# A change to a kernel

A Trainium2 kernel in raw Bass. Each change is traced through the code before it is run; then its result is given, and at the end why.

## The inputs

From the reference program:

~~~python
kernel_name = 'mk_xattn_ffn_d2_seqx_r8_d7d098'
~~~

The reference program's inputs, by name, type and shape:

~~~text
x: float32 [8, 128, 512]
ctx_4096: float32 [8, 128, 512]
mask_1x1xSxS2_ff0: float32 [1, 1, 128, 128]
mask_BxSxS2_bk0: bool [8, 128, 128]
L0_xattn_Wq: float32 [4096, 512]
L0_xattn_Wk: float32 [1024, 512]
L0_xattn_Wv: float32 [1024, 512]
L0_xattn_Wo: float32 [512, 4096]
L0_xattn_q_norm_w: float32 [128]
L0_xattn_k_norm_w: float32 [128]
L0_ffn_A_w: float32 [512, 512]
L0_ffn_B_w: float32 [512, 512]
L0_ffn_Wq_w: float32 [16, 512]
L0_ffn_keys: float32 [64, 16]
L1_xattn_position_bias: float32 [32, 128, 128]
L1_xattn_ln_weight: float32 [512]
L1_xattn_w_q: float32 [4096, 512]
L1_xattn_w_k: float32 [4096, 512]
L1_xattn_w_v: float32 [4096, 512]
L1_xattn_w_out: float32 [512, 4096]
L1_ffn_w1: int32 [5504, 64]
L1_ffn_s1: float32 [11008]
L1_ffn_w2: int32 [5504, 64]
L1_ffn_s2: float32 [11008]
L1_ffn_w3: int32 [5504, 64]
L1_ffn_s3: float32 [11008]
~~~

## The kernel

This version passes the check below. Parts that the changes do not touch are left out, as marked.

~~~python
from contextlib import ExitStack
import concourse.bass as bass
from concourse import mybir
F32 = mybir.dt.float32
F32R = mybir.dt.float32r
I32 = mybir.dt.int32
U8 = mybir.dt.uint8
ALU = mybir.AluOpType
ACT = mybir.ActivationFunctionType
AX = mybir.AxisListType
P = 128
D = 512
KT = D // P
NB = 8
TOK = NB * P
HALF = TOK // 2
H = 32
KVH = 8
GH = H // KVH
GROUPS = H // GH
NE, RANK, RD = 64, 8, 16
HID = 1376
HT = -(-HID // P)
# ... lines 24 to 27 left out
class Chunks:
    def __init__(self, before, pattern, times=1):
# ... lines 30 to 41 left out
    def low(self, t, i):
# ... lines 43 to 50 left out
):
# ... lines 52 to 60 left out
    with ExitStack() as top:
# ... lines 62 to 139 left out
        with ExitStack() as s:
            pk = alloc(s, "pk", [P, 3, D], I32)
            ps = alloc(s, "ps", [P, 3, D])
            sh = alloc(s, "sh", [P, 3, D], I32)
            dq = alloc(s, "dq", [P, 3, D])
            w_g = alloc(s, "w_g", [P, 2, 2, D], F32R)
            w_u = alloc(s, "w_u", [P, 2, 2, D], F32R)
            w_d = alloc(s, "w_d", [P, 2, 2, D], F32R)
            h_t = alloc(s, "h_t", [P, 2, 2, TOK], F32R)
            sl = alloc(s, "sl", [P, 2, HALF])
            hf = alloc(s, "hf", [P, 2, HALF])
        bank = top.enter_context(nc.psum_tensor("bank", [P, 8, 512], F32))
# ... lines 152 to 157 left out
        ln_sems = [{n: sem(f"ln{i}_{n}") for n in ("stats", "aggr", "eps", "rstd", "nmr", "xn", "tr", "high", "low")} for i in range(4)]
# ... lines 159 to 175 left out
        pk_loaded = [sem(f"packed_loaded{i}") for i in range(3)]
        unpacked, scaled, f1_high, f1_low, ab_mm, silu_done, h_done, h_high, h_low, f1_mm, f1_added = (
            sem("f1_" + n) for n in ("unpacked", "scaled", "high", "low", "ab_mm", "silu", "h", "h_high", "h_low", "mm", "added"))
        stored = sem("stored")
        block = top.enter_context(nc.Block())
        def wait_low(eng, chunks, t, i):
            kind, n = chunks.low(t, i)
            eng.wait_ge(w_low_p if kind == "P" else w_low_d, n)
        def wait_lows(eng, chunks, t, first, last):
            for kind in "PD":
                own = [i for i in range(first, last + 1) if chunks.pattern[i] == kind]
                if own:
                    wait_low(eng, chunks, t, own[-1])
        def load(sp, chunks, t, i, src):
            r = i - RAW
            if isinstance(t, int) and chunks.c0 + t * chunks.n + r < 0:
                pass
            elif r >= 0:
                wait_low(sp, chunks, t, r)
            else:
                before, tb, ib = owner(chunks, t, r)
                wait_low(sp, before, tb, ib)
            sp.dma_start(raw[:, chunks.slot(i), :], src).then_inc(raw_loaded[chunks.slot(i)], 16)
        order = [kv_c, q0_c, l0_c, l0e_c, f0_c, l1_c, l1e_c]
        def owner(chunks, t, r):
            if not isinstance(t, int) or t > 0:
# ... lines 202 to 208 left out
            at = b.n * b.times + r
            return b, at // b.n, at % b.n
        def high(act, chunks, t, i, dst):
            act.wait_ge(raw_loaded[chunks.slot(i)], chunks.loaded(t, i))
            act.activation(dst, raw[:, chunks.slot(i), :], ACT.Copy).then_inc(w_high, 1)
        def low(eng, chunks, t, i, dst, dst_high):
            eng.wait_ge(w_high, chunks.high(t, i))
            eng.tensor_tensor(dst, raw[:, chunks.slot(i), :], dst_high.bitcast(F32), ALU.subtract).then_inc(
                w_low_p if chunks.pattern[i] == "P" else w_low_d, 1)
        def product(pe, dst, terms, first=True, final=True, before=None):
            n = len(terms)
            for k, ((lh, ll), (rh, rl)) in enumerate(terms):
                if before:
                    before(k)
                pe.matmul(dst, lh, rh, start=(first and k == 0), stop=False)
                pe.matmul(dst, lh, rl, start=False, stop=False)
                last = pe.matmul(dst, ll, rh, start=False, stop=(final and k == n - 1))
            return last
        def xn_tile(b):
            return [(xn_t[:, 0, kt, b * P:(b + 1) * P], xn_t[:, 1, kt, b * P:(b + 1) * P]) for kt in range(KT)]
        def xn_half(f):
            return [(xn_t[:, 0, kt, f * HALF:(f + 1) * HALF], xn_t[:, 1, kt, f * HALF:(f + 1) * HALF]) for kt in range(KT)]
        def ctx_tile(b):
            return [(wide[:, 0, kt, b * P:(b + 1) * P], wide[:, 1, kt, b * P:(b + 1) * P]) for kt in range(KT)]
# ... lines 233 to 238 left out
        def transposes(pe, dst, src):
            for k in range(4):
                last = pe.transpose(bank[:, dst, k * P:(k + 1) * P], src[:, k * P:(k + 1) * P], ident[:, :])
            return last
        LN_BANKS = ((4, 5), (6, 7), (2, 3), (2, 3))
        def ln_stats(dve, i, b):
            L = ln_sems[i]
# ... lines 246 to 251 left out
        def ln_rstd(pool, i, f):
            L = ln_sems[i]
            pool.wait_ge(L["eps"], f + 1)
            pool.tensor_tensor(rs[:, 4 * f:4 * f + 4], ve[:, 4 * f:4 * f + 4], minus_half[:, 0:4], ALU.pow).then_inc(L["rstd"], 1)
        def ln_nmr(dve, i, f):
            L = ln_sems[i]
            dve.wait_ge(L["rstd"], f + 1)
            dve.scalar_tensor_tensor(nmr[:, 4 * f:4 * f + 4], mv[:, 4 * f:4 * f + 4, 0], -1.0, rs[:, 4 * f:4 * f + 4],
                                     ALU.mult, ALU.mult).then_inc(L["nmr"], 1)
        def ln_apply(act, i, b):
            L = ln_sems[i]
            act.wait_ge(L["nmr"], b // 4 + 1)
            if b >= 2:
                act.wait_ge(L["tr"], b - 1)
            act.activation(xn[:, b % 2, :], x[:, b, :], ACT.Identity, bias=nmr[:, b:b + 1], scale=rs[:, b:b + 1]).then_inc(L["xn"], 1)
        def ln_transpose(pe, i, b, src=None, ready=None):
            L = ln_sems[i]
            pe.wait_ge(ready or L["xn"], b + 1)
            if b >= 2:
                pe.wait_ge(L["low"], b - 1)
            transposes(pe, LN_BANKS[i][b % 2], (src or xn)[:, b % 2, :]).then_inc(L["tr"], 1)
        def ln_high(act, i, b):
            L = ln_sems[i]
            act.wait_ge(L["tr"], b + 1)
            act.activation(xn_t[:, 0, :, b * P:(b + 1) * P], heads4(bank[:, LN_BANKS[i][b % 2], :]), ACT.Copy).then_inc(L["high"], 1)
        def ln_low(dve, i, b):
            L = ln_sems[i]
            dve.wait_ge(L["high"], b + 1)
            dve.tensor_tensor(xn_t[:, 1, :, b * P:(b + 1) * P], heads4(bank[:, LN_BANKS[i][b % 2], :]),
                              xn_t[:, 0, :, b * P:(b + 1) * P].bitcast(F32), ALU.subtract).then_inc(L["low"], 1)
        def kv_slot(m, part, kt):
            return (w_o0 if m % 2 == 0 else kv_w1)[:, part, kt, :]
# ... lines 284 to 287 left out
        def kv_dst(i, part):
            what, m, kt = kv_what(i)
            return wide[:, part, kt, m * HALF:(m + 1) * HALF] if what == "ctx" else kv_slot(m, part, kt)
        def kv_src(i):
            what, m, kt = kv_what(i)
            return ctx_t[m, kt] if what == "ctx" else (l0_k if m < 2 else l0_v)[m % 2, kt]
        def kv_free(eng, i):
            if i == 16:
                eng.wait_ge(kv_mm, 8)
            if i == 20:
                eng.wait_ge(kv_mm, 16)
        def wq_slot(par, part, kt):
            if isinstance(par, int):
                return wide[:, part, kt, par * D:(par + 1) * D]
            return wide[:, part, kt, bass.ds(par * D, D)]
        L0_ITEMS = [("q", 0, 0), ("o", 0, 1), ("o", 1, 1), ("o", 2, 2), ("o", 3, 2), ("q", 1, 3), ("q", 2, 4), ("q", 3, 5)]
        def l0_items(g, b, last):
            if last:
                return [(l0e_c, 0, k, "o", k) for k, bb in enumerate((1, 1, 2, 2)) if bb == b]
            return [(l0_c, g, k, what, piece) for k, (what, piece, bb) in enumerate(L0_ITEMS) if bb == b]
        def l0_dst(g, what, piece, part):
            return w_o0[:, part, piece, :] if what == "o" else wq_slot((g + 1) % 2, part, piece)
        def l0_free(eng, g, b, what, piece):
            first = isinstance(g, int) and g == 0
            if what == "o" and piece == 0:
                if first:
                    eng.wait_ge(kv_mm, 32)
                else:
                    eng.wait_ge(o_mm, 8 * g)
        def f0_dst(i, part):
# ... lines 318 to 325 left out
            if F0_X <= i < F0_Q:
                return wide[:, part, i - F0_X, 0:HALF]
            if F0_Y <= i < F0_Q1:
                return wide[:, part, i - F0_Y, HALF:TOK]
# ... lines 330 to 345 left out
        def f0_free(eng, i):
            if i == F0_A:
                eng.wait_ge(q_mm, 56)
            if i == F0_B:
                eng.wait_ge(q_mm, 64)
            if i == F0_K:
                eng.wait_ge(o_mm, 64)
            if i == F0_X:
                eng.wait_ge(z_mm, NB)
            if i == F0_Y:
                eng.wait_ge(f0_mm, NB)
        F0_EARLY = {3: (F0_R, F0_A), 4: (F0_A + 1, F0_A + 2), 5: (F0_A + 3,), 6: (F0_B, F0_B + 1), 7: (F0_B + 2, F0_B + 3)}
        def l1_items(g, j, last):
            if last:
                return [(l1e_c, 0, L1E[(j, w)], w) for w in "oqk" if (j, w) in L1E]
            return [(l1_c, g, 4 * j + k, w) for k, w in enumerate("oqkv")]
# ... lines 362 to 369 left out
        def l1_src(g, j, what):
            n = 4 * g + j
            if what == "v":
                return l1_v[bass.ds(g + 1, 1), j].rearrange("a p n -> (a p) n")
            w, k = {"q": (l1_q, n + 2), "k": (l1_k, n + 2), "o": (l1_o, n)}[what]
            return w[k] if isinstance(k, int) else w[bass.ds(k, 1)].rearrange("a p n -> (a p) n")
        def l1_free(eng, g, j, what):
            if what == "q":
                eng.wait_ge(k1_mm, 8 * g + 2 * j + 2)
            if what == "o" and not (isinstance(g, int) and g == 0 and j < 2):
                eng.wait_ge(o1_mm, 16 * g + 8 * (j // 2))
            if what == "v" and j == 0:
                eng.wait_ge(v1_mm, 8 * g + 8)
        def groups(eng, body):
            body(0, True, False)
# ... lines 385 to 390 stand in the diff
                load(sp, kv_c, 0, i, kv_src(i))
                if i == 11:
                    for b in range(NB):
                        sp.dma_start(x[:, b, :], x_in[b]).then_inc(x_loaded, 16)
            for i in range(4):
                load(sp, q0_c, 0, i, l0_q[0, i])
            def group(g, first, last):
                for b in range(NB):
                    for chunks, t, i, what, piece in l0_items(g, b, last):
                        if what == "o":
                            h = GH * g + piece
                            src = l0_o[h] if isinstance(h, int) else l0_o[bass.ds(h, 1)].rearrange("a p n -> (a p) n")
                        else:
                            src = l0_q[g + 1, piece] if isinstance(g, int) else l0_q[bass.ds(g + 1, 1), piece].rearrange("a p n -> (a p) n")
                        load(sp, chunks, t, i, src)
            groups(sp, group)
            for i in range(f0_c.n):
                load(sp, f0_c, 0, i, f0_src(i))
                if i == F0_K:
                    sp.wait_ge(o_mm, 64)
                    sp.dma_start(lnw[:, :], ln_w.partition_broadcast(P)).then_inc(lnw_loaded, 16)
            sp.wait_ge(ln_sems[2]["tr"], NB)
            for h in range(2):
                sp.dma_start(b_sb[:, h, :], bias[h]).then_inc(bias_loaded[h], 16)
            def group1(g, first, last):
                for j in range(GH):
                    for chunks, t, i, what in l1_items(g, j, last):
                        load(sp, chunks, t, i, l1_src(g, j, what))
                    if not (last and j >= 2):
                        n = 4 * g + j
                        src = bias[n + 2] if isinstance(n, int) else bias[bass.ds(n + 2, 1)].rearrange("a p n -> (a p) n")
                        sp.wait_ge(s1_biased, 2 * n + 2)
                        sp.dma_start(b_sb[:, j % 2, :], src).then_inc(bias_loaded[j % 2], 16)
# ... lines 424 to 435 stand in the diff
            sp.wait_ge(stored, 16 * NB)
        @block.gpsimd
        def _(pool):
            pool.memset(minus_half[:, :], -0.5).then_inc(ones_set, 1)
            pool.memset(ident[:, :], 0.0).then_inc(ident_set, 1)
            pool.wait_ge(ident_set, 1)
            pool.affine_select(out=ident[:, :], in_=ident[:, :], compare_op=ALU.not_equal, fill=1.0, base=0,
                               pattern=[[-1, P]], channel_multiplier=1).then_inc(ident_set, 1)
            pool.wait_ge(ones_set, 1)
            at = {0: range(0, 12), 1: range(12, 16), 9: range(16, 20), 17: range(20, 24)}
            for i in range(24):
                for c in at.get(i, ()):
                    if kv_c.pattern[c] == "P":
                        low(pool, kv_c, 0, c, kv_dst(c, 1), kv_dst(c, 0))
# ... lines 450 to 457 left out
            for c in range(4):
                if q0_c.pattern[c] == "P":
                    low(pool, q0_c, 0, c, wq_slot(0, 1, c), wq_slot(0, 0, c))
            def square(s, b):
                pool.wait_ge(q_out, s + 1)
                if not (isinstance(s, int) and s == 0):
                    pool.wait_ge(q_sum, s)
                pool.tensor_tensor(q_sq[:, :], q_raw[:, b % 2, :], q_raw[:, b % 2, :], ALU.mult).then_inc(q_squared, 1)
            def normalise(s, b):
                pool.wait_ge(q_eps, s + 1)
                if not (isinstance(s, int) and s == 0):
# ... lines 469 to 476 left out
            def group(g, first, last):
                for b in range(NB):
# ... lines 479 to 483 left out
                    for chunks, t, i, what, piece in l0_items(g, b, last):
                        if chunks.pattern[i] == "P":
                            low(pool, chunks, t, i, l0_dst(g, what, piece, 1), l0_dst(g, what, piece, 0))
                    if last:
                        for i in F0_EARLY.get(b, ()):
                            low(pool, f0_c, 0, i, f0_dst(i, 1), f0_dst(i, 0))
# ... lines 490 to 492 left out
            def low0(first, last):
                for i in range(first, last):
                    low(pool, f0_c, 0, i, f0_dst(i, 1), f0_dst(i, 0))
# ... lines 496 to 500 left out
            def residual(f):
                for b in range(4 * f, 4 * f + 4):
                    pool.wait_ge(ln_sems[2]["xn"], b + 1)
# ... lines 504 to 506 left out
            rms(0)
            ln_rstd(pool, 2, 1)
            residual(0)
            rms(1)
            low0(F0_Y, F0_Q1)
            residual(1)
            low0(F0_Q1, F0_N)
            def group1(g, first, last):
                for j in range(GH):
# ... lines 516 to 532 stand in the diff
                             (shr[:, :], shift_r), (keys[:, :], f0_keys)):
                act.dma_start(dst, src).then_inc(small_loaded, 16)
            def kv_high(i):
                kv_free(act, i)
                high(act, kv_c, 0, i, kv_dst(i, 0))
            for i in range(12):
                kv_high(i)
            ahead = {1: range(12, 16), 9: range(16, 20), 17: range(20, 24)}
            for i in range(32):
# ... lines 542 to 545 left out
                if m < 2:
                    if i >= 4:
                        act.wait_ge(kt_mm, i - 3)
                    act.activation(k_raw[:, i % 4, :], bank[:, i % 2, :], ACT.Copy)
# ... lines 550 to 552 left out
                else:
                    act.activation(v0[:, b, (m - 2) * D:(m - 1) * D], bank[:, i % 2, :], ACT.Copy).then_inc(kv_out, 1)
                if 20 <= i < 20 + NB:
                    ln_apply(act, 0, i - 20)
                if 22 <= i < 22 + NB:
                    ln_high(act, 0, i - 22)
# ... lines 559 to 562 left out
            def q_evac(s, b):
                act.wait_ge(q_mm, s + 1)
                if not (isinstance(s, int) and s < 2):
                    act.wait_ge(qt_mm, s - 1)
                act.activation(q_raw[:, b % 2, :], bank[:, 0, :], ACT.Copy).then_inc(q_out, 1)
            q_evac(0, 0)
            q_evac(1, 1)
            def pt_evac(s):
                act.wait_ge(pt_mm, s + 1)
                if not (isinstance(s, int) and s == 0):
                    act.wait_ge(pv_mm, s)
                act.activation(p_t0[:, :], bank[:, 3, :], ACT.Copy).then_inc(pt_out, 1)
            def ot_evac(s, b):
                act.wait_ge(pv_mm, s + 1)
                if not (isinstance(s, int) and s < 2):
                    act.wait_ge(o_mm, s - 1)
                act.activation(o_t0[:, b % 2, 0, :], bank[:, 5, :], ACT.Copy).then_inc(ot_high, 1)
# ... lines 580 to 586 left out
            def group(g, first, last):
                for b in range(NB):
                    s = NB * g + b
                    head = first and b == 0
# ... lines 591 to 607 left out
                    if last:
                        for i in F0_EARLY.get(b, ()):
                            high0(i)
                        if b == 7:
                            ln_apply(act, 1, 0)
                            ln_apply(act, 1, 1)
            groups(act, group)
            s = NB * GROUPS
            ln_high(act, 1, 0)
            ln_high(act, 1, 1)
            pt_evac(s - 1)
            ln_apply(act, 1, 2)
            ln_apply(act, 1, 3)
            ln_high(act, 1, 2)
            ln_high(act, 1, 3)
            ot_evac(s - 1, 1)
            def r_evac(f):
                act.wait_ge(r_mm, f + 1)
                act.activation(qr[:, f * HALF:(f + 1) * HALF], bank[0:RD, 3, :], ACT.Copy).then_inc(r_out, 1)
            def z_evac(b):
                act.wait_ge(z_mm, b + 1)
                act.activation(z[:, b, :], bank[:, b % 2, :], ACT.Copy).then_inc(z_out, 1)
            ln_apply(act, 1, 4)
            ln_apply(act, 1, 5)
# ... lines 632 to 634 left out
            for b in (4, 5):
                ln_high(act, 1, b)
                ln_apply(act, 1, b + 2)
                z_evac(b - 2)
            ln_high(act, 1, 6)
            ln_high(act, 1, 7)
# ... lines 641 to 648 left out
            for b in range(NB):
# ... lines 650 to 652 left out
                act.activation(z_t[:, b % 2, 0, :], bank[:, 4 + b % 2, :], ACT.Copy).then_inc(zt_high, 1)
                if b == 0:
                    high0(F0_Q)
            def squares(f):
                act.wait_ge(ln_sems[2]["nmr"], f + 1)
                for b in range(4 * f, 4 * f + 4):
                    if b >= 1:
                        act.wait_ge(ln2_ss, b)
                    act.activation(rep1[:, :, :].rearrange("p b e -> p (b e)"), x[:, b, :], ACT.Square, bias=nmr[:, b:b + 1],
                                   scale=rs[:, b:b + 1], accum_out=hs[:, b:b + 1]).then_inc(ln2_ss, 1)
            def apply2(b):
# ... lines 664 to 666 left out
                ln_apply(act, 2, b)
            def qk_evac(n, j, k):
                act.wait_ge(q1_mm if k < 2 else k1_mm, 2 * n + k % 2 + 1)
                dst = (q_t1 if k < 2 else k_t1)[:, j % 2, (k % 2) * HALF:(k % 2 + 1) * HALF]
                act.activation(dst, bank[:, k % 2, :], ACT.Copy).then_inc(q1_out if k < 2 else k1_out, 1)
            def v_evac(g, b):
                act.wait_ge(v1_mm, 8 * g + b + 1)
                act.activation(v1[:, b, :], bank[:, 6 + b % 2, :], ACT.Copy).then_inc(v1_out, 1)
# ... lines 675 to 678 left out
            for b in range(4):
                v_evac(0, b)
                ln_high(act, 2, b)
# ... lines 682 to 689 left out
            for b in range(4, NB):
                v_evac(0, b)
                ln_high(act, 2, b)
# ... lines 693 to 698 left out
            def group1(g, first, last):
                for j in range(GH):
                    n = 4 * g + j
                    head0 = first and j == 0
                    end = last and j == GH - 1
# ... lines 704 to 709 left out
                    for f in range(2):
# ... lines 711 to 717 left out
                        if not end:
# ... lines 719 to 721 left out
                    for f in range(2):
# ... lines 723 to 725 left out
                        act.activation(p_t1[:, f, :], bank[:, 4, :], ACT.Copy).then_inc(pt1_out, 1)
                        if not end:
                            qk_evac(n + 1, j + 1, 2 + f)
                        act.wait_ge(pv1_mm, 2 * n + f + 1)
                        if not (first and j < 2):
                            act.wait_ge(o1_mm, 16 * g + 8 * (j // 2))
                        act.activation(o_t1[:, j % 2, 0, f * HALF:(f + 1) * HALF], bank[:, 5, :], ACT.Copy).then_inc(ot1_high, 1)
                        if f == 0:
                            item(1)
                    item(2)
                    item(3)
                    if j == GH - 1 and not last:
# ... lines 738 to 787 stand in the diff
                if chunks.pattern[i] == "D":
                    low(dve, chunks, t, i, dst(1), dst(0))
            for i in range(12):
                lows(kv_c, 0, i, lambda q: kv_dst(i, q))
            dve.wait_ge(small_loaded, 16 * 7)
            dve.scalar_tensor_tensor(qk_w[:, :], qn_w[:, :], float(P) ** 0.5, kn_w[:, :], ALU.mult, ALU.mult).then_inc(qk_w_set, 1)
            dve.wait_ge(qk_w_set, 1)
            for i in range(20):
                if i < 16:
# ... lines 797 to 809 left out
                if 3 <= i < 19:
# ... lines 811 to 813 left out
                    dst = k_t[:, :].rearrange("p (g t) -> p g t", g=KVH)[:, 4 * m:4 * m + 4, b * P:(b + 1) * P]
                    dve.tensor_scalar(dst, heads4(bank[:, 2, :]), qk_w[:, 0:1], None, ALU.mult).then_inc(kt_out, 1)
# ... lines 816 to 818 left out
            ln_nmr(dve, 0, 0)
            ln_nmr(dve, 0, 1)
# ... lines 821 to 824 left out
            def q_sums(s):
                dve.wait_ge(q_squared, s + 1)
                if not (isinstance(s, int) and s == 0):
# ... lines 828 to 830 left out
                if not (isinstance(s, int) and s == 0):
                    dve.wait_ge(q_rstd, s)
                dve.tensor_scalar(sc0[:, 3, :], sc0[:, 7, :], EPS * P, None, ALU.add).then_inc(q_eps, 1)
            def qt_evac(s):
                dve.wait_ge(qt_mm, s + 1)
                if not (isinstance(s, int) and s == 0):
# ... lines 837 to 844 left out
            def ot_lo(s, b):
                dve.wait_ge(ot_high, s + 1)
                dve.tensor_tensor(o_t0[:, b % 2, 1, :], bank[:, 5, :], o_t0[:, b % 2, 0, :].bitcast(F32), ALU.subtract).then_inc(ot_low, 1)
            def w_lows(g, b, last):
                for chunks, t, i, what, piece in l0_items(g, b, last):
                    if chunks.pattern[i] == "D":
                        low(dve, chunks, t, i, l0_dst(g, what, piece, 1), l0_dst(g, what, piece, 0))
            def group(g, first, last):
                for b in range(NB):
                    s = NB * g + b
                    head = first and b == 0
# ... lines 856 to 861 left out
                    if not (first and b < 2):
                        dve.wait_ge(pv_mm, s - 1)
                    src = v0[:, b, g * P:(g + 1) * P] if isinstance(g, int) else v0[:, b, bass.ds(g * P, P)]
                    dve.tensor_copy(v_st[:, b % 2, :], src).then_inc(v_staged, 1)
                    if b == 2:
                        w_lows(g, b, last)
                    if not (first and b < 3):
                        if not (first and b == 3):
# ... lines 870 to 888 left out
                    if last and b == 6:
                        ln_nmr(dve, 1, 0)
# ... lines 891 to 904 left out
            ln_nmr(dve, 1, 1)
# ... lines 906 to 915 left out
            dve.tensor_tensor(gate[:, :, :], scr[:, :, :], top1[:, :, 0:1].broadcast_to([P, NB, NE]), ALU.subtract).then_inc(sub_done, 1)
# ... lines 917 to 940 left out
            for b in range(NB):
# ... lines 942 to 944 left out
                dve.tensor_tensor(z_t[:, b % 2, 1, :], bank[:, 4 + b % 2, :], z_t[:, b % 2, 0, :].bitcast(F32), ALU.subtract).then_inc(zt_low, 1)
# ... lines 946 to 949 left out
                if b == 5:
                    ln_nmr(dve, 2, 0)
# ... lines 952 to 954 left out
            def weighted(b):
                dve.wait_ge(ln_sems[2]["xn"], b + 1)
                dve.wait_ge(ln2_rr, b // 4 + 1)
                if b >= 2:
                    dve.wait_ge(ln_sems[2]["tr"], b - 1)
# ... lines 960 to 964 left out
            ln_nmr(dve, 2, 1)
            for b in range(4):
                ln_low(dve, 2, b)
                if b < 2:
                    weighted(b + 2)
            rms(1)
            weighted(4)
            weighted(5)
            for b in range(4, NB):
# ... lines 974 to 983 stand in the diff
                else:
                    for c in range(4):
                        a = sh[:, k, :].rearrange("p (a c) -> p a c", c=4)[:, :, c]
# ... lines 987 to 996 stand in the diff
            dve.tensor_scalar(m1[:, :, :], m1u[:, :, :], -1.0, -MASKED, ALU.add, ALU.mult).then_inc(mask_set, 1)
            dve.wait_ge(mask_set, 1)
            def group1(g, first, last):
                for j in range(GH):
                    n = 4 * g + j
                    head0 = first and j == 0
                    par = j % 2
                    for f in range(2):
                        k = 2 * n + f
                        dve.wait_ge(s1_mm, k + 1)
                        if f == 0:
                            dve.wait_ge(bias_loaded[par], 16 * ((GH // 2) * g + j // 2 + 1))
                        if not head0:
                            dve.wait_ge(p1_exp, k - 1)
                        dve.tensor_tensor(sm1[:, f], bank[:, 2 + f, :].rearrange("p (b n) -> p b n", b=4), repeat(b_sb[:, par, :], 4),
# ... lines 1012 to 1015 left out
                        dve.tensor_reduce(nmx1[:, f], sm1[:, f], AX.X, ALU.max, negate=True).then_inc(s1_max, 1)
                        dve.wait_ge(s1_max, k + 1)
                        dve.tensor_scalar(nmx1[:, f], nmx1[:, f], -MAX_FLOOR, None, ALU.min).then_inc(s1_floor, 1)
                    for f in range(2):
                        k = 2 * n + f
                        dve.wait_ge(p1_exp, k + 1)
                        dve.tensor_scalar(inv1[:, f], sum1[:, f], 1e-30, None, ALU.max).then_inc(p1_guard, 1)
                        dve.wait_ge(p1_guard, k + 1)
                        dve.reciprocal(inv1[:, f], inv1[:, f]).then_inc(p1_inv, 1)
# ... lines 1025 to 1038 stand in the diff
                        if not (first and j == 1):
                            dve.wait_ge(x1_added, u - 7)
                        elif b == 0:
                            dve.wait_ge(ln2_res, NB)
                        dve.tensor_tensor(x[:, b, :], bank[:, 6 + b % 2, :], x[:, b, :], ALU.add).then_inc(x1_added, 1)
                        if last and j == 3:
                            dve.wait_ge(x1_added, u + 1)
                            ln_stats(dve, 3, b)
# ... lines 1047 to 1084 stand in the diff
            for i in range(32):
                m, b = i // 8, i % 8
                before = None
                if i == 0:
                    before = lambda kt: wait_lows(pe, kv_c, 0, 2 * kt, 2 * kt + 1)
                elif i == 4:
                    before = lambda kt: wait_lows(pe, kv_c, 0, 8 + kt, 8 + kt)
                elif b == 0:
                    before = lambda kt: wait_lows(pe, kv_c, 0, 8 + 4 * m + kt, 8 + 4 * m + kt)
                if i >= 2:
                    pe.wait_ge(kv_out, i - 1)
                product(pe, bank[:, i % 2, :], [(l, (kv_slot(m, 0, kt), kv_slot(m, 1, kt))) for kt, l in enumerate(ctx_tile(b))],
# ... lines 1097 to 1105 left out
            def q_mms(s, b, par, before):
                if not (isinstance(s, int) and s == 0):
                    pe.wait_ge(q_out, s)
                product(pe, bank[:, 0, :], [(l, (wq_slot(par, 0, kt), wq_slot(par, 1, kt))) for kt, l in enumerate(xn_tile(b % NB))],
                        before=before).then_inc(q_mm, 1)
            def q_transposes(s, b):
                pe.wait_ge(q_hat, s + 1)
                if not (isinstance(s, int) and s == 0):
                    pe.wait_ge(qt_out, s)
                transposes(pe, 2, q_raw[:, b % 2, :]).then_inc(qt_mm, 1)
            pe.wait_ge(ln_sems[0]["low"], NB)
            pe.wait_ge(kt_out, 16)
            q_mms(0, 0, 0, lambda kt: wait_lows(pe, q0_c, 0, kt, kt))
            q_mms(1, 1, 0, None)
            q_transposes(0, 0)
            def pt(s):
                pe.wait_ge(p_norm, s + 1)
                if not (isinstance(s, int) and s == 0):
                    pe.wait_ge(pt_out, s)
                transposes(pe, 3, p0[:, :, :].rearrange("p h n -> p (h n)")).then_inc(pt_mm, 1)
            def pv(s, b):
                pe.wait_ge(pt_out, s + 1)
                pe.wait_ge(v_staged, s + 1)
                if not (isinstance(s, int) and s == 0):
                    pe.wait_ge(ot_low, s)
                pe.matmul(bank[:, 5, :], v_st[:, b % 2, :], p_t0[:, :], start=True, stop=True).then_inc(pv_mm, 1)
            def project(s, b, before=None):
                pe.wait_ge(ot_low, s + 1)
                if not (isinstance(s, int) and s == 0):
                    pe.wait_ge(x_added, s)
                product(pe, bank[:, 1, :], [((o_t0[:, b % 2, 0, h * P:(h + 1) * P], o_t0[:, b % 2, 1, h * P:(h + 1) * P]),
                                             (w_o0[:, 0, h, :], w_o0[:, 1, h, :])) for h in range(GH)], before=before).then_inc(o_mm, 1)
            def group(g, first, last):
                for b in range(NB):
                    s = NB * g + b
                    head = first and b == 0
# ... lines 1142 to 1144 left out
                    at = g * TOK + b * P
                    rhs = k_t[:, at:at + P] if isinstance(at, int) else k_t[:, bass.ds(at, P)]
# ... lines 1147 to 1151 left out
                    if not (last and b >= 6):
                        if b < 6:
                            q_mms(s + 2, b + 2, g % 2, None)
                        else:
                            need = (lambda kt: wait_lows(pe, l0_c, g, 4 + kt if kt else 0, 4 + kt if kt else 0)) if b == 6 else None
# ... lines 1157 to 1161 left out
                    if not (first and b < 2):
# ... lines 1163 to 1178 left out
            def router(f):
                pe.wait_ge(ln_sems[1]["low"], 4 * f + 4)
# ... lines 1181 to 1184 left out
                terms = [((w_r[:, 0, kt * P:(kt + 1) * P], w_r[:, 1, kt * P:(kt + 1) * P]), r) for kt, r in enumerate(xn_half(f))]
                product(pe, bank[:, 3, :], terms).then_inc(r_mm, 1)
            def experts(b):
# ... lines 1188 to 1193 left out
                product(pe, bank[:, b % 2, :], [(l, (wide[:, 0, kt, 0:D], wide[:, 1, kt, 0:D])) for kt, l in enumerate(xn_tile(b))]).then_inc(z_mm, 1)
# ... lines 1195 to 1219 left out
            for b in range(NB):
# ... lines 1221 to 1223 left out
                terms = [((z_t[:, b % 2, 0, kt * P:(kt + 1) * P], z_t[:, b % 2, 1, kt * P:(kt + 1) * P]),
                          (wide[:, 0, kt, D:2 * D], wide[:, 1, kt, D:2 * D])) for kt in range(KT)]
                product(pe, bank[:, 6 + b % 2, :], terms).then_inc(f0_mm, 1)
                if b + 2 < NB:
                    zt(b + 2)
            def qk(n, j, k, pieces=range(KT)):
                w = (w_q1 if k < 2 else w_k1)[:, j % 2]
                f = k % 2
                if pieces[0] == 0 and not (isinstance(n, int) and n == 0):
# ... lines 1233 to 1236 left out
                tokens = xn_half(f) if k < 2 else [
                    (wide[:, 0, kt, f * HALF:(f + 1) * HALF], wide[:, 1, kt, f * HALF:(f + 1) * HALF]) for kt in range(KT)]
                mm = product(pe, bank[:, f, :], [((w[:, 0, kt * P:(kt + 1) * P], w[:, 1, kt * P:(kt + 1) * P]), tokens[kt]) for kt in pieces],
                             first=pieces[0] == 0, final=pieces[-1] == KT - 1)
                if pieces[-1] == KT - 1:
                    mm.then_inc(q1_mm if k < 2 else k1_mm, 1)
            def values(g, b, first):
                if first:
# ... lines 1245 to 1250 left out
                product(pe, bank[:, 6 + b % 2, :], [(l, (w_v1[:, 0, kt, :], w_v1[:, 1, kt, :])) for kt, l in enumerate(ctx_tile(b))]
# ... lines 1252 to 1263 left out
            pe.wait_ge(ln_sems[2]["low"], 4)
            pe.wait_ge(k1_out, 1)
            qk(0, 0, 0)
            pe.wait_ge(ln_sems[2]["low"], NB)
            pe.wait_ge(k1_out, 2)
            qk(0, 0, 1)
            def group1(g, first, last):
                for j in range(GH):
                    n = 4 * g + j
                    head0 = first and j == 0
                    end = last and j == GH - 1
                    for f in range(2):
# ... lines 1276 to 1279 left out
                        elif f == 0:
                            pe.wait_ge(ln_sems[2]["low"], NB)
                        for b in range(4):
                            at = (4 * f + b) * P
                            mm = pe.matmul(bank[:, 2 + f, b * P:(b + 1) * P], q_t1[:, j % 2, at:at + P], k_t1[:, j % 2, at:at + P],
                                           start=True, stop=True)
                        mm.then_inc(s1_mm, 1)
                    if not end:
                        if first and j == 0:
# ... lines 1289 to 1298 left out
                    for f in range(2):
# ... lines 1300 to 1303 left out
                        if not end:
# ... lines 1305 to 1322 left out
                    for b in range(NB if j % 2 else 0):
                        pe.wait_ge(ot1_low, 2 * n + b // 4 + 1)
                        u = 16 * g + 8 * (j // 2) + b
                        if not (first and j == 1 and b < 2):
                            pe.wait_ge(x1_added, u - 1)
                        if j == 1 and b < 2:
                            pe.wait_ge(v1_out, 8 * g + 8)
                        terms = [((o_t1[:, h, 0, b * P:(b + 1) * P], o_t1[:, h, 1, b * P:(b + 1) * P]), (w_o1[:, h, 0, :], w_o1[:, h, 1, :]))
                                 for h in range(2)]
                        product(pe, bank[:, 6 + b % 2, :], terms).then_inc(o1_mm, 1)
                    if j == GH - 1 and not last:
                        wait_lows(pe, l1_c, g, 15, 15)
                        for b in range(NB):
                            values(g + 1, b, False)
# ... lines 1337 to 1368 stand in the diff
    from concourse.bass_utils import run_bass_kernel_spmd
    a = {k: np.asarray(v) for k, v in inputs.items()}
    def columns(w):
        return w.reshape(-1, D, KT, P).transpose(0, 2, 3, 1)
    def heads(w):
        return w.reshape(-1, P, KT, P).transpose(0, 3, 2, 1).reshape(-1, P, D)
    def outs(w):
        return w.reshape(D, -1, P).transpose(1, 2, 0)
    def filled(w, rows):
# ... lines 1378 to 1382 left out
    hidden = HT * P
    gate_up = {}
    for n in ("1", "3"):
        gate_up["p" + n] = heads(filled(both(a["L1_ffn_w" + n]).reshape(HID, D), hidden))
        gate_up["s" + n] = heads(filled(np.repeat(a["L1_ffn_s" + n], 64).reshape(HID, D), hidden))
    down_p = filled(both(a["L1_ffn_w2"]).reshape(D, HID).T, hidden).reshape(HT, P, D)
    down_s = filled(np.repeat(a["L1_ffn_s2"], 64).reshape(D, HID).T, hidden).reshape(HT, P, D)
    lower = (np.arange(P)[:, None] + HID * np.arange(4)[None, :]) % P >= 64
    arrays = {
# ... lines 1392 to 1394 left out
        "ctx_t": a["ctx_4096"].reshape(2, HALF, KT, P).transpose(0, 2, 3, 1),
# ... lines 1396 to 1403 left out
        "f1_p1": gate_up["p1"], "f1_s1": gate_up["s1"], "f1_p3": gate_up["p3"], "f1_s3": gate_up["s3"],
# ... lines 1405 to 1416 left out
~~~

## The check

Each version is built for the chip and then run in the instruction-level simulator with its race detector on. The run must end, and the outputs must be finite and agree with the reference within bounds. A version can fail by a data race, a semaphore race, a deadlock, NaN or inf, wrong values, a read of memory that it has not written, or a refusal by the build. The simulator fills memory that was never written with NaN and refuses most reads of bytes that still belong to an earlier tile.

## Change 1, to the kernel above

~~~diff
--- before.py
+++ after.py
@@ -385,6 +385,14 @@
             with eng.Fori(1, GROUPS - 1) as g:
                 body(g, False, False)
             body(GROUPS - 1, False, True)
+        def tiles(eng, body):
+            for t in range(3):
+                body(t, t % 2)
+            with eng.Fori(1, (HT - 3) // 2) as i:
+                body(i * 2 + 1, 1)
+                body(i * 2 + 2, 0)
+            for t in range(HT - 2, HT + 1):
+                body(t, t % 2)
         @block.sync
         def _(sp):
             for i in range(kv_c.n):
@@ -424,12 +432,16 @@
             groups(sp, group1)
             sp.wait_ge(k1_mm, 2 * H)
             sp.wait_ge(v1_mm, NB * GROUPS)
-            for t in range(HT):
+            def packed(t, first=False):
                 for k, (p, s_) in enumerate(((f1_p1, f1_s1), (f1_p3, f1_s3), (f1_p2, f1_s2))):
-                    if t >= 1:
+                    if not first:
                         sp.wait_ge(scaled, 3 * (t - 1) + k + 1)
-                    sp.dma_start(pk[:, k, :], p[t]).then_inc(pk_loaded[k], 16)
-                    sp.dma_start(ps[:, k, :], s_[t]).then_inc(pk_loaded[k], 16)
+                    for dst, src in ((pk, p), (ps, s_)):
+                        at = src[t] if isinstance(t, int) else src[bass.ds(t, 1)].rearrange("a p n -> (a p) n")
+                        sp.dma_start(dst[:, k, :], at).then_inc(pk_loaded[k], 16)
+            packed(0, True)
+            with sp.Fori(1, HT) as t:
+                packed(t)
             for b in range(NB):
                 sp.wait_ge(f1_added, NB * (HT - 1) + b + 1)
                 sp.dma_start(out[b], x[:, b, :]).then_inc(stored, 16)
@@ -516,17 +528,20 @@
                     for chunks, t, i, what in l1_items(g, j, last):
                         low(pool, chunks, t, i, l1_dst(j, what, 1), l1_dst(j, what, 0))
             groups(pool, group1)
-            def low1(t, k, dst):
+            def low1(t, par, k, dst):
                 pool.wait_ge(f1_high, 3 * t + k + 1)
-                pool.tensor_tensor(dst[:, t % 2, 1, :], dq[:, k, :], dst[:, t % 2, 0, :].bitcast(F32), ALU.subtract).then_inc(f1_low, 1)
-            low1(0, 0, w_g)
+                pool.tensor_tensor(dst[:, par, 1, :], dq[:, k, :], dst[:, par, 0, :].bitcast(F32), ALU.subtract).then_inc(f1_low, 1)
+            low1(0, 0, 0, w_g)
             ln_rstd(pool, 3, 0)
-            low1(0, 1, w_u)
-            low1(0, 2, w_d)
             ln_rstd(pool, 3, 1)
-            for t in range(1, HT):
+            low1(0, 0, 1, w_u)
+            low1(0, 0, 2, w_d)
+            def tile(t, par):
+                if isinstance(t, int) and t + 1 >= HT:
+                    return
                 for k, w in enumerate((w_g, w_u, w_d)):
-                    low1(t, k, w)
+                    low1(t + 1, 1 - par, k, w)
+            tiles(pool, tile)
         @block.scalar
         def _(act):
             for dst, src in ((m0[:, :], mask0), (qn_w[:, :], q_norm), (kn_w[:, :], k_norm), (m1u[:, :, :], mask1), (shl[:, :], shift_l),
@@ -738,50 +753,57 @@
                         for b in range(NB):
                             v_evac(g + 1, b)
             groups(act, group1)
-            def high1(t, k, dst):
+            def high1(t, par, k, dst, reused=True):
                 act.wait_ge(scaled, 3 * t + k + 1)
-                if t >= 2:
+                if reused:
                     if k < 2:
-                        act.wait_ge(ab_mm, 4 * (t - 1))
+                        act.wait_ge(ab_mm, 4 * t - 4)
                     else:
-                        act.wait_ge(f1_mm, NB * (t - 1))
-                act.activation(dst[:, t % 2, 0, :], dq[:, k, :], ACT.Copy).then_inc(f1_high, 1)
-            def silu(t, f):
+                        act.wait_ge(f1_mm, NB * t - NB)
+                act.activation(dst[:, par, 0, :], dq[:, k, :], ACT.Copy).then_inc(f1_high, 1)
+            def silu(t, f, first):
                 act.wait_ge(ab_mm, 4 * t + 2 * f + 2)
-                if t >= 1:
-                    act.wait_ge(h_done, 2 * (t - 1) + f + 1)
+                if not first:
+                    act.wait_ge(h_done, 2 * t + f - 1)
                 act.activation(sl[:, f, :], bank[:, 2 * f, :], ACT.Silu).then_inc(silu_done, 1)
-            def h_split(t, f):
+            def h_split(t, par, f, reused):
                 act.wait_ge(h_done, 2 * t + f + 1)
-                if t >= 2:
-                    act.wait_ge(f1_mm, NB * (t - 1))
-                act.activation(h_t[:, t % 2, 0, f * HALF:(f + 1) * HALF], hf[:, f, :], ACT.Copy).then_inc(h_high, 1)
-            high1(0, 0, w_g)
+                if reused:
+                    act.wait_ge(f1_mm, NB * t - NB)
+                act.activation(h_t[:, par, 0, f * HALF:(f + 1) * HALF], hf[:, f, :], ACT.Copy).then_inc(h_high, 1)
+            high1(0, 0, 0, w_g, False)
             ln_apply(act, 3, 0)
             ln_apply(act, 3, 1)
             ln_high(act, 3, 0)
             ln_apply(act, 3, 2)
             ln_high(act, 3, 1)
             ln_apply(act, 3, 3)
+            ln_high(act, 3, 2)
+            ln_high(act, 3, 3)
             act.wait_ge(o1_mm, 4 * H)
-            high1(0, 1, w_u)
-            high1(0, 2, w_d)
-            for b in range(4, NB):
+            high1(0, 0, 1, w_u, False)
+            high1(0, 0, 2, w_d, False)
+            ln_apply(act, 3, 4)
+            ln_apply(act, 3, 5)
+            for b in range(6, NB):
                 ln_high(act, 3, b - 2)
                 ln_apply(act, 3, b)
             ln_high(act, 3, 6)
             ln_high(act, 3, 7)
-            high1(1, 0, w_g)
-            high1(1, 1, w_u)
-            for t in range(HT):
-                for f in range(2):
-                    silu(t, f)
-                    h_split(t, f)
-                if t + 1 < HT:
-                    high1(t + 1, 2, w_d)
-                if t + 2 < HT:
-                    high1(t + 2, 0, w_g)
-                    high1(t + 2, 1, w_u)
+            high1(1, 1, 0, w_g, False)
+            high1(1, 1, 1, w_u, False)
+            def tile(t, par):
+                first = isinstance(t, int) and t == 0
+                end = t if isinstance(t, int) else 0
+                for f in range(2 if end < HT else 0):
+                    silu(t, f, first)
+                    h_split(t, par, f, not (isinstance(t, int) and t < 2) )
+                    if f == 0 and end + 1 < HT:
+                        high1(t + 1, 1 - par, 2, w_d, not first)
+                if end + 2 < HT:
+                    high1(t + 2, par, 0, w_g)
+                    high1(t + 2, par, 1, w_u)
+            tiles(act, tile)
         @block.vector
         def _(dve):
             def lows(chunks, t, i, dst):
@@ -974,10 +996,10 @@
                 ln_low(dve, 2, b)
                 if b < 6:
                     weighted(b + 2)
-            def unpack(t, k):
+            def unpack(t, k, first=False):
                 dve.wait_ge(pk_loaded[k], 32 * (t + 1))
-                if t >= 1:
-                    dve.wait_ge(scaled, 3 * (t - 1) + k + 1)
+                if not first:
+                    dve.wait_ge(scaled, 3 * t + k - 2)
                 if k < 2:
                     dve.tensor_scalar(sh[:, k, :], pk[:, k, :], shl[:, 0:1], shr[:, 0:1], ALU.logical_shift_left,
                                       ALU.arith_shift_right).then_inc(unpacked, 1)
@@ -987,10 +1009,10 @@
                         i = pk[:, k, :].rearrange("p (a c) -> p a c", c=4)[:, :, c]
                         u = dve.tensor_scalar(a, i, shl[:, c:c + 1], shr[:, c:c + 1], ALU.logical_shift_left, ALU.arith_shift_right)
                     u.then_inc(unpacked, 1)
-            def scale(t, k):
+            def scale(t, k, first=False):
                 u = 3 * t + k
                 dve.wait_ge(unpacked, u + 1)
-                if t >= 1:
+                if not first:
                     dve.wait_ge(f1_low, u - 2)
                 dve.tensor_tensor(dq[:, k, :], sh[:, k, :], ps[:, k, :], ALU.mult).then_inc(scaled, 1)
             dve.wait_ge(zt_mm, NB)
@@ -1025,14 +1047,12 @@
                         dve.wait_ge(p1_inv, k + 1)
                         dve.tensor_tensor(p1[:, f], p1[:, f], over(inv1[:, f], P), ALU.mult).then_inc(p1_norm, 1)
                     for f in range(2):
+                        if last and j == 3:
+                            for k in range(3):
+                                (scale if f else unpack)(0, k, True)
                         dve.wait_ge(ot1_high, 2 * n + f + 1)
                         dve.tensor_tensor(o_t1[:, par, 1, f * HALF:(f + 1) * HALF], bank[:, 5, :],
                                           o_t1[:, par, 0, f * HALF:(f + 1) * HALF].bitcast(F32), ALU.subtract).then_inc(ot1_low, 1)
-                    if last and j == 3:
-                        for k in range(3):
-                            unpack(0, k)
-                        for k in range(3):
-                            scale(0, k)
                     for b in range(NB if j % 2 else 0):
                         u = 16 * g + 8 * (j // 2) + b
                         dve.wait_ge(o1_mm, u + 1)
@@ -1047,38 +1067,37 @@
                             if b == 5:
                                 ln_nmr(dve, 3, 0)
             groups(dve, group1)
-            ln_nmr(dve, 3, 1)
-            for b in range(2):
+            for b in range(4):
                 ln_low(dve, 3, b)
+                if b == 0:
+                    ln_nmr(dve, 3, 1)
             for k in range(3):
                 unpack(1, k)
-            for b in range(2, NB):
+            for b in range(4, NB):
                 ln_low(dve, 3, b)
             for k in range(3):
                 scale(1, k)
-            for t in range(HT + 1):
-                if t < HT:
-                    for f in range(2):
+            def tile(t, par):
+                first = isinstance(t, int) and t == 0
+                end = t if isinstance(t, int) else 1
+                for f in range(2):
+                    if end < HT:
                         dve.wait_ge(silu_done, 2 * t + f + 1)
-                        if t >= 1:
-                            dve.wait_ge(h_low, 2 * (t - 1) + f + 1)
+                        if not first:
+                            dve.wait_ge(h_low, 2 * t + f - 1)
                         dve.tensor_tensor(hf[:, f, :], bank[:, 2 * f + 1, :], sl[:, f, :], ALU.mult).then_inc(h_done, 1)
                         dve.wait_ge(h_high, 2 * t + f + 1)
-                        dve.tensor_tensor(h_t[:, t % 2, 1, f * HALF:(f + 1) * HALF], hf[:, f, :],
-                                          h_t[:, t % 2, 0, f * HALF:(f + 1) * HALF].bitcast(F32), ALU.subtract).then_inc(h_low, 1)
-                if t + 2 < HT:
-                    for k in range(3):
-                        unpack(t + 2, k)
-                if t >= 1:
-                    for b in range(NB):
-                        u = NB * (t - 1) + b
-                        dve.wait_ge(f1_mm, u + 1)
-                        if t >= 2:
-                            dve.wait_ge(f1_added, u - NB + 1)
+                        dve.tensor_tensor(h_t[:, par, 1, f * HALF:(f + 1) * HALF], hf[:, f, :],
+                                          h_t[:, par, 0, f * HALF:(f + 1) * HALF].bitcast(F32), ALU.subtract).then_inc(h_low, 1)
+                    for b in range(4 * f, 4 * f + 4) if not first else ():
+                        dve.wait_ge(f1_mm, NB * t - NB + b + 1)
+                        if not (isinstance(t, int) and t == 1):
+                            dve.wait_ge(f1_added, NB * t - 2 * NB + b + 1)
                         dve.tensor_tensor(x[:, b, :], bank[:, 4 + b % 4, :], x[:, b, :], ALU.add).then_inc(f1_added, 1)
-                if t + 2 < HT:
-                    for k in range(3):
-                        scale(t + 2, k)
+                    if end + 2 < HT:
+                        for k in range(3):
+                            (scale if f else unpack)(t + 2, k)
+            tiles(dve, tile)
         @block.tensor
         def _(pe):
             pe.wait_ge(ident_set, 2)
@@ -1337,32 +1356,37 @@
             groups(pe, group1)
             for b in range(4):
                 ln_transpose(pe, 3, b)
-            def gate_up(t):
-                pe.wait_ge(f1_low, 3 * t + 2)
+            def gate_up(t, par, f):
+                first = isinstance(t, int) and t == 0
+                if f == 0:
+                    pe.wait_ge(f1_low, 3 * t + 2)
+                if first:
+                    pe.wait_ge(ln_sems[3]["low"], 4 * f + 4)
+                for k, w in enumerate((w_g, w_u)):
+                    if not first:
+                        pe.wait_ge(h_done, 2 * t + f - 1)
+                    terms = [((w[:, par, 0, kt * P:(kt + 1) * P], w[:, par, 1, kt * P:(kt + 1) * P]), r) for kt, r in enumerate(xn_half(f))]
+                    product(pe, bank[:, 2 * f + k, :], terms).then_inc(ab_mm, 1)
+            def down(t, par, b, reused=True):
+                if reused:
+                    pe.wait_ge(f1_added, NB * t + b - 3)
+                pe.wait_ge(h_low, 2 * t + b // 4 + 1)
+                product(pe, bank[:, 4 + b % 4, :], [((h_t[:, par, 0, b * P:(b + 1) * P], h_t[:, par, 1, b * P:(b + 1) * P]),
+                                                     (w_d[:, par, 0, :], w_d[:, par, 1, :]))]).then_inc(f1_mm, 1)
+            def tile(t, par):
+                first = isinstance(t, int) and t == 0
+                end = t if isinstance(t, int) else 1
                 for f in range(2):
-                    if t == 0 and f == 0:
-                        pe.wait_ge(ln_sems[3]["low"], 4)
-                    if t == 0 and f == 1:
+                    if first and f == 1:
                         for b in range(4, NB):
                             ln_transpose(pe, 3, b)
-                        pe.wait_ge(ln_sems[3]["low"], NB)
-                    for k, w in enumerate((w_g, w_u)):
-                        if t >= 1:
-                            pe.wait_ge(h_done, 2 * (t - 1) + f + 1)
-                        terms = [((w[:, t % 2, 0, kt * P:(kt + 1) * P], w[:, t % 2, 1, kt * P:(kt + 1) * P]), r) for kt, r in enumerate(xn_half(f))]
-                        product(pe, bank[:, 2 * f + k, :], terms).then_inc(ab_mm, 1)
-            gate_up(0)
-            for t in range(HT):
-                if t + 1 < HT:
-                    gate_up(t + 1)
-                pe.wait_ge(f1_low, 3 * t + 3)
-                for b in range(NB):
-                    u = NB * t + b
-                    pe.wait_ge(h_low, 2 * t + b // 4 + 1)
-                    if u >= 4:
-                        pe.wait_ge(f1_added, u - 3)
-                    product(pe, bank[:, 4 + b % 4, :], [((h_t[:, t % 2, 0, b * P:(b + 1) * P], h_t[:, t % 2, 1, b * P:(b + 1) * P]),
-                                                         (w_d[:, t % 2, 0, :], w_d[:, t % 2, 1, :]))]).then_inc(f1_mm, 1)
+                    if end < HT:
+                        gate_up(t, par, f)
+                    if f == 0 and not first:
+                        pe.wait_ge(f1_low, 3 * t)
+                    for b in range(4 * f, 4 * f + 4) if not first else ():
+                        down(t - 1, 1 - par, b, not (isinstance(t, int) and t == 1 and f == 0))
+            tiles(pe, tile)
 def kernel(**inputs):
     import numpy as np
     import concourse.bacc as bacc
~~~

### Trace

1. The diff, hunk by hunk.
- `tiles`: t=0,1,2, then a `Fori(1, (HT-3)//2)`, then HT-2..HT, each with a parity.
- sync: `packed` with `Fori(1, HT)`; touches pk, ps, `pk_loaded`, `scaled`.
- gpsimd: `low1` takes `par`; `ln_rstd(pool, 3, 1)` moves up; `tile` runs t+1; touches w_g/w_u/w_d low halves, dq, `f1_low`.
- scalar: `high1` and `h_split` take `par` and `reused`, `silu` takes `first`; `ln_high` 2 and 3 precede the `o1_mm` wait; the w_d split moves between the halves.
- vector: `unpack`/`scale` rewritten; tile 0's pair moves into the `ot1` loop of the last head; LN order changes; adds split 4+4; touches sh, dq, hf, h_t, x, banks 1, 3, 4-7.
- tensor: `gate_up(t, par, f)` interleaved with `down(t-1)`; banks 0-3 and 4-7.

2. Trip counts. HT = ceil(1376/128) = 11. Static t=0,1,2; `Fori(1, 4)` gives i=1,2,3, so t=(3,4),(5,6),(7,8); then 9,10,11. `groups` uses `Fori(1, GROUPS - 1)` between 0 and 7, so the end is exclusive. All of 0..11 appear once. Parity: `i * 2 + 1` is odd with 1, `i * 2 + 2` even with 0, t=9,10,11 give 1,0,1. Consistent.

3. Guards with a register t. On ACT `end` is 0, on DVE and PE 1, so every "< HT" test is true in the loop. The largest t is 8, so t+2=10 exists. At t=9, `end + 2` is 11: no tile 11 is prepared; ACT still does `high1(10, 0, 2, w_d)`. At t=10 neither. At t=11 ACT does nothing; DVE adds tile 10; PE runs `down(10, ...)`. Pool returns at t=10 and 11, having split 1..10 at t=0..9. Tests such as `not (isinstance(t, int) and t < 2)` short-circuit to True for a register.

4. sync. `packed(t)` waits `scaled` >= 3(t-1)+k+1, the old count. Tile 1, k=0 waits 1; tile 10, k=2 waits 30. Each load gives 32 to `pk_loaded[k]`, and `unpack` waits `32 * (t + 1)`. Can increments of two tiles mix? The next load waits for `scaled` of this tile, which follows `unpack`'s full 32, so no. `heads(...)` gives [11, P, D] sources, and the `bass.ds(t, 1)` view has the form used for `bias`.

5. Weight slots. `high1(t)` for k<2 waits `ab_mm` >= 4t-4, that is gate/up of tiles 0..t-2. For k=2 it waits `f1_mm` >= 8t-8, down of 0..t-2. t=2: 4 and 8; t=10: 36 and 72. Unguarded calls are only tiles 0 and 1; w_d of tile 1 comes through `not first` at t=0. f1_high is issued (0,0),(0,1),(0,2),(1,0),(1,1),(1,2),(2,0),... strictly by 3t+k+1, matching Pool's waits. Low halves follow the same high, so they inherit the wait.

6. sh and dq. `unpack(t,k)` waits `scaled` 3t+k-2 = 3(t-1)+k+1: the previous read of sh[k]. `scale(t,k)` waits `f1_low` u-2 = 3(t-1)+k+1: Pool's read of dq[k], which itself followed ACT's. t=1,k=0: 1 and 1. Closed.

7. Hidden and PSUM. `gate_up` waits `h_done` 2t+f-1: t=1,f=0 gives 1, f=1 gives 2; t=5,f=1 gives 10. h_done of (t-1,f) follows the Silu read of bank 2f and is itself the read of 2f+1. The Silu wait `ab_mm` 4t+2f+2 covers both products of f. hf reuse waits `h_low` 2t+f-1, and DVE has already waited for ACT's `h_high`. h_t reuse: `f1_mm` >= 8t-8. No unordered bank pair.

8. Down. `down(t-1)` waits `f1_added` 8(t-1)+b-3. At t=1: f=0 unguarded for b=0..3, f=1 waits 1..4 for banks 4..7. At t=2, b=0 waits 5: bank 4 was last read by add u=4. At t=11, b=7 waits 84. h_low wait is 2(t-1)+b//4+1, and w_d's is `f1_low` 3t = 3(t-1)+3. Adds wait `f1_mm` 8t-8+b+1, and from t=2 `f1_added` 8(t-2)+b+1, the previous write of x[b]. The last is 88, which the stores expect at 80+b+1.

9. Does the w_d split between the ACT halves make a cycle? In tile t it waits `f1_mm` >= 8t before Silu(t,1). PE needs gate_up(t,1), whose `h_done` 2t came in tile t-1, then down(t-1,4..7), needing `f1_added` 8(t-1)+1..4. DVE makes those adds in its f=0 half, before it waits `silu_done` 2t+2. PE's f1_low 3t is from the previous ACT tile. The w_d split's `scaled` 3(t+1)+3 came from DVE tile t-1, or before tile 0. DVE's `unpack(t+2)` needs a load gated on scale(t+1), already done. `scale(t+2,2)` needs f1_low 3(t+1)+3, after this ACT split, which waits for nothing of DVE's f=1 half. No cycle, for t=0, 5 or 9.

10. Start-up. Pool: low1(0,0), rstd 1, rstd 2, then the other lows. rstd 2 needs eps from DVE's last stats, which do not need low1(0,1), as `scale(0,k,True)` skips `f1_low`. DVE: ln_low 0, ln_nmr 1 (rstd 2), ln_low 1..3. ACT applies 0..3 and does high 0..3 without needing nmr 2; transposes 2 and 3 need low 1 and 2. PE gate_up(0,0) needs `f1_low` 2 and low 4, both reachable; then transposes 4..7. ACT's applies 4 and 5 need tr 3 and 4, present; apply 6 needs tr 5, after high 4. DVE's `unpack(1)` needs scaled 1..3 and the loads of tile 1, which wait for the same counts. No deadlock.

11. LN banks 2 and 3 against gate/up: PE f=0 uses banks 0 and 1, transposes 4..7 use 2 and 3, and gate_up(0,1) waits `ln_sems[3]["low"]` 8. ACT's earlier ln_high 2,3 overwrite xn_t only after tr of set 3, which PE issues after all `qk`; the Trainium skill says matmuls complete in program order. Closed.

12. The early `unpack(0)`/`scale(0)`. They now run before `ot1_high` 2n+1 and 2n+2, so no longer after the last PV reads v1 and p_t1. Could sh, dq or the w_g that follows share bytes with those? The layout lines are left out. What is printed: pk_loaded follows `k1_mm` 64 and `v1_mm` 64, which ends reads of ctx in `wide`. pk, ps, sh, dq are 6144 B each and w_g 8192 B: 32768 B, exactly `wide`'s size if it is [P,2,4,TOK] fp32. Only w_u and w_d then wait `o1_mm` 128. This fits, without proof. Progress: v1_mm 64 is reached at g=6, k1_mm 64 at n=30, so the new wait is met before PE needs `ot1_low`.

13. Forecast. Counts, parities and the cross-engine chain all close. The riskiest new access is the early write of sh and dq, held by sync's `k1_mm` and `v1_mm` waits through `pk_loaded`; a data race there is the residual risk, since the allocation is unseen. A pass is expected.

Verdict before the run: it passes the check (chance of passing: 86 in 100).

### Result

The version passed the check.

## Why change 1 passed

A near version deadlocked:

~~~text
DeadlockException: Deadlock detected!
simulate(): machine quiescent with 11 timeline(s) still parked — deadlock:
  The program has branches, so an instruction said to be still to come may never run.
  Core 0: PL is stuck at I-1246 (TensorTensor, kernel.py:533): f1_high (Sem240) is 33 and must be >= 34. Everything found on this core that adds to it has run; ACT I-3015 (Activation, kernel.py:761) is the last in program order.
  Core 0: SP is stuck at I-10560 (EventSemaphore, just after kernel.py:447): barrier_Pool_Activation_PE_DVE_SP_release (Sem97) is 0 and must be >= 1. PL I-10563 (EventSemaphore) would add 4, but comes 9 instructions after I-1246, where PL is stuck.
[cut]
~~~

From that version to this one:

~~~diff
--- before.py
+++ after.py
@@ -538,4 +538,6 @@
             low1(0, 0, 2, w_d)
             def tile(t, par):
+                if isinstance(t, int) and t + 1 >= HT:
+                    return
                 for k, w in enumerate((w_g, w_u, w_d)):
                     low1(t + 1, 1 - par, k, w)
~~~

`tiles` runs its body for t = 0 to `HT`, that is 0 to 11, because vector and tensor still have tile 10's down products and adds to do at t = 11. Pool's body works one tile ahead with `low1(t + 1, 1 - par, k, w)`, so it must stop after t = 9. The lines `if isinstance(t, int) and t + 1 >= HT:` and `return` do that. The register trips reach only t = 8, so no loop trip needs the guard.

Without those two lines, Pool at t = 10 calls `low1(11, ...)`, which waits `f1_high` >= 3 * 11 + 0 + 1 = 34. ACT splits 11 tiles of 3 pieces, 33 in all, since its calls are bounded by `end + 1 < HT` and `end + 2 < HT`. The near version's message gives these numbers: PL stuck at I-1246, `f1_high (Sem240) is 33 and must be >= 34`, every adder already run. SP waits at I-10560 for a release that Pool would send after I-1246.

The deciding rule comes from the code and agrees with the message: a wait may not exceed the increments its producers issue. In the kernel before the change, `for t in range(1, HT)` bounded Pool's calls.

On a chip. No chip run of this version is shown, and a pass in the simulator leaves that open.

The trace in hindsight. The forecast was right. Step 3 decided it: Pool returns at t = 10 and 11, having split tiles 1 to 10.

Step 9 is false in "PE's f1_low 3t is from the previous ACT tile". `f1_low` 3t is the w_d piece of tile t-1, whose high half ACT issues in tile t-2 for t >= 2, and before tile 0 for t = 1. The conclusion of no cycle stands.

Step 12 rested on the left-out layout and guessed at a fit with `wide`. The pass shows that the simulator's race detector found nothing there, but not the allocation itself.

To carry over. When several engines share a loop helper that runs extra trips to drain a pipeline, check each engine's look-ahead body at the last static trips, and compare its highest wait with the total its producer increments.
